# A change to a kernel

A Trainium2 kernel in raw Bass. Each change is traced through the code before it is run; then its result is given, and at the end why.

## The inputs

From the reference program:

~~~python
kernel_name = 'mk_cond_resid_d2_seqx_r8_3fe478'
~~~

The reference program's inputs, by name, type and shape:

~~~text
x: float32 [8, 128, 128]
itok_B_0_8: int32 [8]
itok_B_0_2: int32 [8]
L0_cond_W1: float32 [10, 128, 32]
L0_cond_b1: float32 [10, 32]
L0_cond_W2: float32 [10, 32, 128]
L0_cond_b2: float32 [10, 128]
L0_cond_gamma: float32 [10, 128]
L0_cond_beta: float32 [10, 128]
L1_cond_expert_wi: float32 [4, 128, 512]
L1_cond_expert_wo: float32 [4, 512, 128]
L1_cond_share_wi: float32 [3, 128, 512]
L1_cond_share_wo: float32 [3, 512, 128]
L1_cond_gate_vecs: float32 [3, 4]
L1_cond_gate_w1: float32 [512, 128]
L1_cond_gate_w2: float32 [128, 4]
~~~

## The kernel

This version passes the check below. Lines that stand in the diff are not repeated here, as marked.

~~~python
from contextlib import ExitStack
import concourse.bass as bass
from concourse import mybir
def conditional_residual_mlps(
    nc: bass.Bass,
    x: bass.AP,
    language: bass.AP,
    kind: bass.AP,
    W1: bass.AP,
    b1: bass.AP,
    W2: bass.AP,
    b2: bass.AP,
    gamma: bass.AP,
    beta: bass.AP,
    expert_wi: bass.AP,
    expert_wo: bass.AP,
    share_wi: bass.AP,
    share_wo: bass.AP,
    gate_vecs: bass.AP,
    gate_w1: bass.AP,
    gate_w2: bass.AP,
    out: bass.AP,
):
    f32 = mybir.dt.float32
    f32r = mybir.dt.float32r
    i32 = mybir.dt.int32
    ALU = mybir.AluOpType
    ACT = mybir.ActivationFunctionType
    AX = mybir.AxisListType
    B, S, D = x.shape
    L, _, A = W1.shape
    E, _, F = expert_wi.shape
    SH = share_wi.shape[0]
    T = gate_vecs.shape[0]
    G = SH + 1
    P = 128
    HB = P // A
    NH = B // HB
    HT = HB * S
    FC = F // P
    M = SH + E
    EPS = 1e-5
    assert S == P and D == P and HT == 512 and E == T + 1 and NH == 2 and FC == 4
    ORDER = [[0, 1, 2, 3, 4, 5, 6], [3, 4, 5, 6, 0, 1, 2]]
    RUNS = [(h, m) for h in range(NH) for m in ORDER[h]]
# ... lines 46 to 51 stand in the diff
        def sb(name, shape, dt=f32):
            return ctx.enter_context(nc.sbuf_tensor(name, shape, dt))
        def sem(name):
            return ctx.enter_context(nc.semaphore(name))
        x_in = sb("x_in", [P, B, D])
        lang_p = sb("lang_p", [P, B], i32)
        kind_p = sb("kind_p", [P, B], i32)
        W1s = sb("W1s", [P, B, A])
        W2s = sb("W2s", [P, NH, D])
        b1_l = sb("b1_l", [L, HB, A])
        par_l = sb("par_l", [L, 3, D])
        gv = sb("gv", [P, T, E])
        gw1 = sb("gw1", [P, G, D])
        gw2 = sb("gw2", [P, G])
        w_raw = sb("w_raw", [P, 2, M, F])
        ident = sb("ident", [P, P])
        ones = sb("ones", [P, P])
# ... lines 69 to 92 stand in the diff
        gs = sb("gs", [P, T])
        kind_f = sb("kind_f", [P, B])
        wt = sb("wt", [P, 2, T, B])
        wexp = sb("wexp", [P, E, B])
        gprod = sb("gprod", [P, NH, HB, G])
        gmax = sb("gmax", [P, NH, HB])
        ge = sb("ge", [P, NH, HB, G])
# ... lines 100 to 115 stand in the diff
        s_w1 = [sem(f"s_w1_half{h}") for h in range(NH)]
        s_w2 = [sem(f"s_w2_half{h}") for h in range(NH)]
# ... lines 118 to 131 stand in the diff
        s_h0a = [sem(f"s_h0a{h}") for h in range(NH)]
        s_y = sem("s_y")
        s_xb = sem("s_xb")
# ... lines 135 to 144 stand in the diff
        s_mm1 = sem("s_mm1")
        s_hh = sem("s_hh")
        s_hl = sem("s_hl")
        s_mm2 = sem("s_mm2")
        s_out = sem("s_out")
        s_gvq = sem("s_gvq")
        s_gve = sem("s_gve")
        s_gvp = sem("s_gvp")
        s_wexp = sem("s_wexp")
        s_ga = sem("s_ga")
        s_gp = sem("s_gp")
        s_gl = sem("s_gl")
        s_gd = sem("s_gd")
        s_ge = sem("s_ge")
        s_g = sem("s_g")
        s_comb = sem("s_comb")
        s_ot = sem("s_ot")
        s_o = sem("s_o")
        s_store = sem("s_store")
        s_dve = sem("s_dve")
        s_pool = sem("s_pool")
        def half(h):
            return slice(h * HB, (h + 1) * HB)
        def cols(h):
# ... lines 169 to 174 stand in the diff
        READS[LAST] = HB
        def reads_until(r):
            return sum(READS[:r + 1])
        block = ctx.enter_context(nc.Block())
        @block.sync
        def _(sp):
            sp.dma_start(lang_p[:, :], on_all(language)).then_inc(s_lang, 16)
            sp.dma_start(x_in[:, half(0), :], x[half(0), :, :].rearrange("b s d -> s b d")).then_inc(s_x[0], 16)
            def load_wi(m):
                src = share_wi[m, :, :] if m < SH else expert_wi[m - SH, :, :]
                sp.dma_start(w_raw[:, 0, m, :], src).then_inc(s_wi[m], 16)
            def load_wo(m):
                src = share_wo[m, :, :] if m < SH else expert_wo[m - SH, :, :]
                sp.dma_start(w_raw[:, 1, m, :].rearrange("p (c d) -> p c d", d=D),
                             src.rearrange("(c p) d -> p c d", p=P)).then_inc(s_wo[m], 16)
            def load_adapters(h):
                langs = [sp.value_load(lang_p[0:1, b:b + 1], min_val=0, max_val=L - 1)
                         for b in range(h * HB, (h + 1) * HB)]
                for j, lang in enumerate(langs):
                    sp.dma_start(W1s[:, h * HB + j, :],
                                 W1[bass.ds(lang, 1), :, :].rearrange("l d a -> (l d) a")).then_inc(s_w1[h], 16)
# ... lines 196 to 205 stand in the diff
                load_wi(m)
                load_wo(m)
            sp.dma_start(gw1[:, :, :], gate_w1.rearrange("(i p) d -> p i d", p=P)).then_inc(s_gate, 16)
            sp.dma_start(gw2[:, :], gate_w2).then_inc(s_gate, 16)
            for b in range(B):
                sp.wait_ge(s_o, b + 1)
                sp.dma_start(out[b, :, :], o_sb[:, b, :]).then_inc(s_store, 16)
            sp.wait_ge(s_store, 16 * B)
        @block.gpsimd
        def _(pool):
            chain = [0]
            def link(ins):
                chain[0] += 1
                ins.then_inc(s_pool, 1)
                pool.wait_ge(s_pool, chain[0])
            nc.gpsimd.iota(lang_no[:, :], pattern=[[0, 1]], base=0, channel_multiplier=1,
                           allow_small_or_imprecise_dtypes=True).then_inc(s_langno, 1)
# ... lines 223 to 254 stand in the diff
            pool.wait_ge(s_gvp, 1)
            for k in range(2):
                for t in range(T):
                    dst = wexp[:, E - 1 if k else 0, :] if t == (T - 1) * k else wt[:, k, t, :]
                    link(nc.gpsimd.tensor_scalar(dst, kind_f[:, :], float(t), gq[:, t, t + k:t + k + 1],
                                                 ALU.is_equal, ALU.mult))
            nc.gpsimd.tensor_tensor(wexp[:, 1:E - 1, :], wt[:, 0, 1:T, :], wt[:, 1, 0:T - 1, :],
# ... lines 262 to 295 stand in the diff
                act.wait_ge(s_out, reads_until(r - 1)) if r else None
                nc.scalar.activation(mix[:, 1 + m, cols(h)], acc[r % 2][:, :], ACT.Copy).then_inc(s_out, 1)
# ... lines 298 to 325 stand in the diff
            def link(ins):
# ... lines 327 to 332 stand in the diff
            nc.vector.tensor_scalar(onehot[:, :], lang_f[:, :], lang_no[:, :], None, ALU.is_equal).then_inc(s_onehot, 1)
            def x_transposed(h):
                dve.wait_ge(s_xt, h + 1)
                nc.vector.tensor_copy(xT[:, cols(h)], xt_ps[:, :]).then_inc(s_xtc, 1)
            def adapter_relu(h, js):
                dve.wait_ge(s_h0, h + 1)
                dve.wait_ge(s_zero, 1)
# ... lines 340 to 371 stand in the diff
                nc.vector.tensor_tensor(wl[:, k, m, :], w_raw[:, k, m, :], wh[:, k, m, :].bitcast(f32),
# ... lines 373 to 381 stand in the diff
                dst, src, w = mix[:, 0, seq(b)], acc[r % 2][:, seq(j)], wexp[:, m - SH, b:b + 1]
                if j == 0:
                    dve.wait_ge(s_mm2, (r + 1) * FC)
                    dve.wait_ge(s_out, reads_until(r - 1)) if r else None
                if m == SH:
                    dve.wait_ge(s_wexp, 1)
                    nc.vector.tensor_scalar(dst, src, w, None, ALU.mult).then_inc(s_out, 1)
                else:
                    nc.vector.scalar_tensor_tensor(out=dst, in0=src, scalar=w, in1=dst, op0=ALU.mult,
                                                   op1=ALU.add).then_inc(s_out, 1)
# ... lines 392 to 403 stand in the diff
            def gate_weights(h):
                dve.wait_ge(s_ge, h + 1)
                link(nc.vector.tensor_reduce(gsum[:, h, :], ge[:, h, :, :], AX.X, ALU.add))
                link(nc.vector.reciprocal(grec[:, h, :], gsum[:, h, :]))
# ... lines 408 to 491 stand in the diff
                pe.wait_ge(s_x[h], 16)
                if h:
                    pe.wait_ge(s_xtc, h)
                for j in range(HB):
                    mm = nc.tensor.transpose(xt_ps[:, seq(j)], x_in[:, h * HB + j, :], ident[:, :])
                mm.then_inc(s_xt, 1)
            def adapter_in(h):
                pe.wait_ge(s_xtc, h + 1)
                pe.wait_ge(s_w1[h], 16 * HB)
                if h:
                    pe.wait_ge(s_h0a[h - 1], HB)
                nc.tensor.matmul(w1_ps[:, :], W1s[:, half(h), :], xT[:, cols(h)],
                                 start=True, stop=True).then_inc(s_h0, 1)
            def residual(h):
                if h:
                    pe.wait_ge(s_xtc, NH)
                nc.tensor.matmul(y_ps[h][:, :], ident[:, :], x_in[:, half(h), :], start=True, stop=False,
                                 skip_group_check=True)
                for j in range(HB):
                    nc.tensor.matmul(y_ps[h][:, seq(j)], onehot[:, h * HB + j:h * HB + j + 1].to_broadcast([L, P]),
                                     par_l[:, 0, :], start=False, stop=False, skip_group_check=True)
            def adapter_out(h):
                pe.wait_ge(s_w2[h], 16 * HB)
                pe.wait_ge(s_h0a[h], HB)
                for j in range(HB):
# ... lines 517 to 533 stand in the diff
                if c == 0 and h == 0:
# ... lines 535 to 547 stand in the diff
                nc.tensor.matmul(dst, wh[:, 0, m, w], lo, start=False, stop=True).then_inc(s_mm1, 1)
            def second_product(u):
                r, c = UNITS[u]
                h, m = RUNS[r]
                dst, w = acc[r % 2][:, :], slice(c * P, (c + 1) * P)
# ... lines 553 to 621 stand in the diff
        'L0_cond_beta', 'L1_cond_expert_wi', 'L1_cond_expert_wo', 'L1_cond_share_wi', 'L1_cond_share_wo',
        'L1_cond_gate_vecs', 'L1_cond_gate_w1', 'L1_cond_gate_w2']
def kernel(**inputs):
    import numpy as _np
    import concourse.bacc as _bacc
    from concourse import mybir as _mybir
    from concourse.bass_utils import run_bass_kernel_spmd as _run
    nc = _bacc.Bacc("TRN2", target_bir_lowering=False, num_devices=1)
    arrays, args = {}, []
    for name in _INS:
        a = _np.ascontiguousarray(inputs[name])
        arrays[f"in_{name}_dram"] = a
        args.append(nc.dram_tensor(f"in_{name}_dram", a.shape, _mybir.dt.from_np(a.dtype), kind="ExternalInput").ap())
    shape = inputs['x'].shape
    args.append(nc.dram_tensor("out_0_dram", shape, _mybir.dt.from_np(_np.dtype('float32')),
                               kind="ExternalOutput").ap())
    conditional_residual_mlps(nc, *args)
    r = _run(nc, [arrays], core_ids=[0])
    return r.results[0]["out_0_dram"]
~~~

## The check

Each version is built for the chip and then run in the instruction-level simulator with its race detector on. The run must end, and the outputs must be finite and agree with the reference within bounds. A version can fail by a data race, a semaphore race, a deadlock, NaN or inf, wrong values, a read of memory that it has not written, or a refusal by the build. The simulator fills memory that was never written with NaN and refuses most reads of bytes that still belong to an earlier tile.

## Change 1, to the kernel above

~~~diff
--- before.py
+++ after.py
@@ -46,6 +46,13 @@
     UNITS = [(r, c) for r in range(len(RUNS)) for c in range(FC)]
     LAST = len(RUNS) - 1
     HALF_RUNS = M
+    WARM = 8
+    NBUF = 3
+    AHEAD = NBUF - 1
+    PAIR = 2
+    PAIRS = B // PAIR
+    FIRST = HALF_RUNS * FC + 15
+    RESULTS = [8, 10, 12, 14]
     GATE = 3
     ctx = ExitStack()
     with ctx:
@@ -69,24 +76,27 @@
         lang_no = sb("lang_no", [L, 1])
         lang_f = sb("lang_f", [L, B])
         onehot = sb("onehot", [L, B])
-        b1_c = sb("b1_c", [P, B])
-        par = sb("par", [P, B, 2, D])
+        cols_c = sb("cols_c", [P, 3, B])
+        warm = sb("warm", [P, HT], mybir.dt.bfloat16)
         xT = sb("xT", [P, B * S])
         hbd = sb("hbd", [P, NH, HT])
-        x_beta = sb("x_beta", [P, B, D])
-        yg = sb("yg", [P, B, D])
+        xT_beta = sb("xT_beta", [P, B * S])
+        z = sb("z", [P, B, D])
         stats = sb("stats", [P, B, 6])
         mv = sb("mv", [P, B, 2])
-        minus_half = sb("minus_half", [P, HB])
+        minus_half = sb("minus_half", [P, PAIR])
         ve = sb("ve", [P, B])
         rstd = sb("rstd", [P, B])
-        x1 = sb("x1", [P, B, D])
+        x1T = sb("x1T", [P, B * S])
         x1h = sb("x1h", [P, B * S], f32r)
         x1l = sb("x1l", [P, B * S], f32r)
         wh = sb("wh", [P, 2, M, F], f32r)
         wl = sb("wl", [P, 2, M, F], f32r)
-        hh = sb("hh", [P, 2, HT], f32r)
-        hl = sb("hl", [P, 2, HT], f32r)
+        hh = sb("hh", [P, NBUF, HT], f32r)
+        hl = sb("hl", [P, NBUF, HT], f32r)
+        fh = sb("fh", [P, FC * HB], f32r)
+        fl = sb("fl", [P, FC * HB], f32r)
+        first_out = sb("first_out", [P, HB])
         mix = sb("mix", [P, G, B * S])
         gq = sb("gq", [P, T, E])
         gm = sb("gm", [P, T])
@@ -100,16 +110,24 @@
         gsum = sb("gsum", [P, NH, HB])
         grec = sb("grec", [P, NH, HB])
         g = sb("g", [P, NH, HB, G])
+        prod = sb("prod", [P, G, S])
+        prod2 = sb("prod2", [P, G // 2, S])
+        prod1 = sb("prod1", [P, S])
         comb = sb("comb", [P, B, S])
         o_sb = sb("o_sb", [P, B, D])
         bank = [ctx.enter_context(nc.psum_tensor(f"bank{n}", [P, 512], f32)) for n in range(8)]
-        h_ps = bank[0:2]
-        acc = bank[2:4]
-        xt_ps = bank[4]
-        y_ps = [bank[6], bank[4]]
-        w1_ps = bank[5]
-        x1_ps = bank[7]
-        t_ps = [bank[4], bank[6]]
+        h_ps = bank[0:NBUF]
+        cols_ps = bank[0]
+        acc = bank[3:5]
+        xt_ps = bank[5]
+        w1_ps = bank[6]
+        y_ps = [bank[7], bank[5]]
+        zt_ps = [bank[1:3], [bank[6], bank[5]]]
+        gh_ps = bank[6]
+        gl_ps = bank[7]
+        t_ps = [bank[5], bank[7]]
+        fh_ps = bank[6]
+        fo_ps = bank[7]
         s_lang, s_kind, s_b1in, s_par, s_gv, s_gate = (
             sem(n) for n in ("s_lang", "s_kind", "s_b1in", "s_par", "s_gv", "s_gate"))
         s_x = [sem(f"s_x_half{h}") for h in range(NH)]
@@ -118,14 +136,14 @@
         s_wi = [sem(f"s_wi{m}") for m in range(M)]
         s_wo = [sem(f"s_wo{m}") for m in range(M)]
         s_ident = sem("s_ident")
+        s_gb = sem("s_gb")
         s_ones = sem("s_ones")
         s_langno = sem("s_langno")
         s_zero = sem("s_zero")
         s_onehot = sem("s_onehot")
-        s_b1 = sem("s_b1")
-        s_b1c = sem("s_b1c")
-        s_pb = sem("s_pb")
-        s_pbc = sem("s_pbc")
+        s_warm = sem("s_warm")
+        s_cols = sem("s_cols")
+        s_colsc = sem("s_colsc")
         s_xt = sem("s_xt")
         s_xtc = sem("s_xtc")
         s_h0 = sem("s_h0")
@@ -135,10 +153,11 @@
         s_stat = sem("s_stat")
         s_mv = sem("s_mv")
         s_rstd = sem("s_rstd")
-        s_cent = sem("s_cent")
+        s_z = sem("s_z")
+        s_zt = sem("s_zt")
         s_x1 = sem("s_x1")
-        s_x1t = sem("s_x1t")
         s_x1h = sem("s_x1h")
+        s_fm, s_fh, s_fl, s_fo, s_foc = (sem(n) for n in ("s_fm", "s_fh", "s_fl", "s_fo", "s_foc"))
         s_x1l = sem("s_x1l")
         s_wh = [sem(f"s_wh{m}") for m in range(M)]
         s_wl = [sem(f"s_wl{m}") for m in range(M)]
@@ -169,6 +188,8 @@
             return slice(h * HT, (h + 1) * HT)
         def seq(b):
             return slice(b * S, (b + 1) * S)
+        def pair(n):
+            return slice(n * PAIR * S, (n + 1) * PAIR * S)
         def on_all(row):
             return row.rearrange("(a b) -> a b", a=1).to_broadcast([P, B])
         READS = [1 if m < SH else HB for _, m in RUNS]
@@ -196,10 +217,10 @@
                 for j, lang in enumerate(langs):
                     sp.dma_start(W2s[A * j:A * j + A, h, :],
                                  W2[bass.ds(lang, 1), :, :].rearrange("l a d -> (l a) d")).then_inc(s_w2[h], 16)
+            sp.dma_start(x_in[:, half(1), :], x[half(1), :, :].rearrange("b s d -> s b d")).then_inc(s_x[1], 16)
+            load_wi(0)
             sp.wait_ge(s_lang, 16)
             load_adapters(0)
-            sp.dma_start(x_in[:, half(1), :], x[half(1), :, :].rearrange("b s d -> s b d")).then_inc(s_x[1], 16)
-            load_wi(0)
             load_wo(0)
             load_adapters(1)
             for m in range(1, M):
@@ -223,32 +244,27 @@
             link(nc.gpsimd.memset(ident[:, :], 0.0))
             nc.gpsimd.affine_select(out=ident[:, :], in_=ident[:, :], compare_op=ALU.not_equal, fill=1.0,
                                     base=0, pattern=[[-1, P]], channel_multiplier=1).then_inc(s_ident, 1)
+            pool.dma_start(par_l[:, 1, :], gamma).then_inc(s_gb, 16)
+            pool.dma_start(par_l[:, 2, :], beta).then_inc(s_gb, 16)
             pool.dma_start(gv[:, :, :].rearrange("p t e -> p (t e)"),
                            gate_vecs.rearrange("(o t) e -> o (t e)", o=1).to_broadcast([P, T * E])).then_inc(s_gv, 16)
             pool.dma_start(kind_p[:, :], on_all(kind)).then_inc(s_kind, 16)
-            nc.gpsimd.memset(hbd[:, :, :], 0.0).then_inc(s_zero, 1)
-            nc.gpsimd.memset(ones[:, :], 1.0).then_inc(s_ones, 1)
             link(nc.gpsimd.memset(minus_half[:, :], -0.5))
-            def add_beta(h):
-                pool.wait_ge(s_x[h], 16)
-                pool.wait_ge(s_pbc, HB * (h + 1))
-                nc.gpsimd.tensor_tensor(x_beta[:, half(h), :], x_in[:, half(h), :], par[:, half(h), 1, :],
-                                        ALU.add).then_inc(s_xb, 1)
-            def inverse_deviation(h):
-                pool.wait_ge(s_mv, HB * (h + 1))
-                link(nc.gpsimd.tensor_scalar(ve[:, half(h)], mv[:, half(h), 1], EPS, None, ALU.add))
-                nc.gpsimd.tensor_tensor(rstd[:, half(h)], ve[:, half(h)], minus_half[:, :],
-                                        ALU.pow).then_inc(s_rstd, 1)
+            def inverse_deviation(n):
+                pool.wait_ge(s_mv, PAIR * (n + 1))
+                b = slice(n * PAIR, (n + 1) * PAIR)
+                link(nc.gpsimd.tensor_scalar(ve[:, b], mv[:, b, 1], EPS, None, ALU.add))
+                nc.gpsimd.tensor_tensor(rstd[:, b], ve[:, b], minus_half[:, :], ALU.pow).then_inc(s_rstd, 1)
             def weights_low(m):
                 for k in range(2):
                     pool.wait_ge(s_wh[m], k + 1)
                     nc.gpsimd.tensor_tensor(wl[:, k, m, :], w_raw[:, k, m, :], wh[:, k, m, :].bitcast(f32),
                                             ALU.subtract).then_inc(s_wl[m], 1)
-            add_beta(0)
             inverse_deviation(0)
-            add_beta(1)
             inverse_deviation(1)
             weights_low(1)
+            inverse_deviation(2)
+            inverse_deviation(3)
             weights_low(2)
             pool.wait_ge(s_kind, 16)
             link(nc.gpsimd.tensor_copy(kind_f[:, :], kind_p[:, :]))
@@ -262,34 +278,42 @@
                                     ALU.add).then_inc(s_wexp, 1)
             for m in range(SH, M):
                 weights_low(m)
+            pool.wait_ge(s_g, 1)
+            for b in range(HB):
+                link(nc.gpsimd.tensor_tensor(prod[:, :, :], mix[:, :, seq(b)],
+                                             g[:, 0, b, :].unsqueeze(2).to_broadcast([P, G, S]), ALU.mult))
+                link(nc.gpsimd.tensor_tensor(prod2[:, :, :], prod[:, 0:2, :], prod[:, 2:4, :], ALU.add))
+                link(nc.gpsimd.tensor_tensor(prod1[:, :], prod2[:, 0, :], prod2[:, 1, :], ALU.add))
+                nc.gpsimd.tensor_tensor(comb[:, b, :], prod1[:, :], x1T[:, seq(b)], ALU.add).then_inc(s_comb, 1)
         @block.scalar
         def _(act):
             act.dma_start(b1_l[:, :, :], b1.rearrange("l (r a) -> l r a", r=1).to_broadcast([L, HB, A])).then_inc(s_b1in, 16)
-            for n, v in enumerate((b2, gamma, beta)):
-                act.dma_start(par_l[:, n, :], v).then_inc(s_par, 16)
-            def copy_params(b):
-                act.wait_ge(s_pb, b + 1)
-                nc.scalar.activation(par[:, b, :, :].rearrange("p n d -> p (n d)"), bank[b % 4][:, 0:2 * D],
-                                     ACT.Copy).then_inc(s_pbc, 1)
+            act.dma_start(par_l[:, 0, :], b2).then_inc(s_par, 16)
+            def add_beta(h):
+                act.wait_ge(s_colsc, 1)
+                act.wait_ge(s_xtc, h + 1)
+                for b in range(h * HB, (h + 1) * HB):
+                    nc.scalar.activation(xT_beta[:, seq(b)], xT[:, seq(b)], ACT.Identity,
+                                         bias=cols_c[:, 2, b:b + 1]).then_inc(s_xb, 1)
             def adapter_relu(h, js):
                 act.wait_ge(s_h0, h + 1)
-                act.wait_ge(s_b1c, 1)
+                act.wait_ge(s_colsc, 1)
                 act.wait_ge(s_zero, 1)
                 for j in js:
                     rows = slice(A * j, A * j + A)
                     nc.scalar.activation(hbd[rows, h, seq(j)], w1_ps[rows, seq(j)], ACT.Relu,
-                                         bias=b1_c[rows, h * HB + j:h * HB + j + 1]).then_inc(s_h0a[h], 1)
-            def x1_high(h):
-                act.wait_ge(s_x1t, h + 1)
-                nc.scalar.activation(x1h[:, cols(h)], x1_ps[:, :], ACT.Copy).then_inc(s_x1h, 1)
+                                         bias=cols_c[rows, 0, h * HB + j:h * HB + j + 1]).then_inc(s_h0a[h], 1)
+            def x1_high(n):
+                act.wait_ge(s_x1, n + 1)
+                nc.scalar.activation(x1h[:, pair(n)], x1T[:, pair(n)], ACT.Copy).then_inc(s_x1h, 1)
             def weights_high(m, k):
                 act.wait_ge((s_wi, s_wo)[k][m], 16)
                 nc.scalar.activation(wh[:, k, m, :], w_raw[:, k, m, :], ACT.Copy).then_inc(s_wh[m], 1)
             def hidden_high(u):
                 act.wait_ge(s_mm1, u + 1)
-                if u >= 2:
-                    act.wait_ge(s_mm2, u - 1)
-                nc.scalar.activation(hh[:, u % 2, :], h_ps[u % 2][:, :], ACT.Relu).then_inc(s_hh, 1)
+                if u >= NBUF:
+                    act.wait_ge(s_mm2, u - NBUF + 1)
+                nc.scalar.activation(hh[:, u % NBUF, :], h_ps[u % NBUF][:, :], ACT.Relu).then_inc(s_hh, 1)
             def shared_output(r):
                 h, m = RUNS[r]
                 act.wait_ge(s_mm2, (r + 1) * FC)
@@ -298,28 +322,48 @@
             def gate_exp(h):
                 act.wait_ge(s_gd, h + 1)
                 nc.scalar.activation(ge[:, h, :, :], ge[:, h, :, :], ACT.Exp).then_inc(s_ge, 1)
-            for b in range(HB):
-                copy_params(b)
+            def first_high():
+                act.wait_ge(s_fm, 1)
+                nc.scalar.activation(fh[:, :], fh_ps[:, 0:FC * HB], ACT.Relu).then_inc(s_fh, 1)
+            def first_output():
+                act.wait_ge(s_fo, 1)
+                nc.scalar.activation(first_out[:, :], fo_ps[:, 0:HB], ACT.Copy).then_inc(s_foc, 1)
+            def result(b):
+                act.wait_ge(s_ot, b + 1)
+                nc.scalar.activation(o_sb[:, b, :], t_ps[b % 2][:, 0:S], ACT.Copy).then_inc(s_o, 1)
+            weights_high(0, 0)
+            add_beta(0)
+            adapter_relu(0, (0, 1))
             act.wait_ge(s_gvq, 1)
             nc.scalar.activation(gq[:, :, :], gq[:, :, :], ACT.Exp).then_inc(s_gve, 1)
-            adapter_relu(0, (0, 1))
-            for b in range(HB, B):
-                copy_params(b)
-            weights_high(0, 0)
+            weights_high(0, 1)
+            add_beta(1)
             adapter_relu(1, range(HB))
-            weights_high(0, 1)
             x1_high(0)
+            x1_high(1)
             for u, (r, c) in enumerate(UNITS):
                 hidden_high(u)
-                if u == 2:
-                    x1_high(1)
+                if u == 0:
+                    x1_high(2)
+                if u == 1:
+                    x1_high(3)
                 if r < M - 1 and c in (0, 1):
                     weights_high(r + 1, c)
-                if c == 0 and r and RUNS[r - 1][1] < SH:
+                if c == 2 and r and RUNS[r - 1][1] < SH:
                     shared_output(r - 1)
-                if u == HALF_RUNS * FC + GATE + 1:
+                v = u - HALF_RUNS * FC - GATE
+                if v == 3:
                     gate_exp(0)
-            gate_exp(1)
+                if v in RESULTS:
+                    result(RESULTS.index(v))
+                if u == FIRST + 1:
+                    first_high()
+                if u == FIRST + 3:
+                    first_output()
+                if u == LAST * FC + 3:
+                    gate_exp(1)
+            for b in range(HB, B):
+                result(b)
         @block.vector
         def _(dve):
             chain = [0]
@@ -327,6 +371,9 @@
                 chain[0] += 1
                 ins.then_inc(s_dve, 1)
                 dve.wait_ge(s_dve, chain[0])
+            nc.vector.memset(warm[:, :], 0.0).then_inc(s_warm, 1)
+            nc.vector.memset(hbd[:, :, :], 0.0).then_inc(s_zero, 1)
+            nc.vector.memset(ones[:, :], 1.0).then_inc(s_ones, 1)
             dve.wait_ge(s_lang, 16)
             link(nc.vector.tensor_copy(lang_f[:, :], lang_p[0:L, :]))
             dve.wait_ge(s_langno, 1)
@@ -340,32 +387,36 @@
                 for j in js:
                     rows = slice(A * j, A * j + A)
                     nc.vector.tensor_scalar(hbd[rows, h, seq(j)], w1_ps[rows, seq(j)],
-                                            b1_c[rows, h * HB + j:h * HB + j + 1], 0.0, ALU.add,
+                                            cols_c[rows, 0, h * HB + j:h * HB + j + 1], 0.0, ALU.add,
                                             ALU.max).then_inc(s_h0a[h], 1)
             def norm_stats(h):
                 dve.wait_ge(s_y, h + 1)
-                for j in range(HB):
-                    nc.vector.bn_stats(stats[:, h * HB + j, :], y_ps[h][:, seq(j)]).then_inc(s_stat, 1)
-                for b in range(h * HB, (h + 1) * HB):
-                    dve.wait_ge(s_stat, b + 1)
-                    nc.vector.bn_aggr(mv[:, b, :], stats[:, b, :]).then_inc(s_mv, 1)
-                for j in range(HB):
-                    b = h * HB + j
+                for n in range(2 * h, 2 * h + 2):
+                    for b in range(n * PAIR, (n + 1) * PAIR):
+                        nc.vector.bn_stats(stats[:, b, :], y_ps[h][:, seq(b - h * HB)]).then_inc(s_stat, 1)
+                    for b in range(n * PAIR, (n + 1) * PAIR):
+                        dve.wait_ge(s_stat, b + 1)
+                        nc.vector.bn_aggr(mv[:, b, :], stats[:, b, :]).then_inc(s_mv, 1)
+            def norm_apply(n):
+                h = n // 2
+                dve.wait_ge(s_rstd, n + 1)
+                for b in range(n * PAIR, (n + 1) * PAIR):
                     dve.wait_ge(s_mv, b + 1)
-                    dve.wait_ge(s_pbc, b + 1)
-                    nc.vector.scalar_tensor_tensor(out=yg[:, b, :], in0=y_ps[h][:, seq(j)], scalar=mv[:, b, 0:1],
-                                                   in1=par[:, b, 0, :], op0=ALU.subtract,
-                                                   op1=ALU.mult).then_inc(s_cent, 1)
-            def norm_apply(h):
-                dve.wait_ge(s_rstd, h + 1)
-                dve.wait_ge(s_xb, h + 1)
-                for b in range(h * HB, (h + 1) * HB):
-                    dve.wait_ge(s_cent, b + 1)
-                    nc.vector.scalar_tensor_tensor(out=x1[:, b, :], in0=yg[:, b, :], scalar=rstd[:, b:b + 1],
-                                                   in1=x_beta[:, b, :], op0=ALU.mult, op1=ALU.add).then_inc(s_x1, 1)
-            def x1_low(h):
-                dve.wait_ge(s_x1h, h + 1)
-                nc.vector.tensor_tensor(x1l[:, cols(h)], x1_ps[:, :], x1h[:, cols(h)].bitcast(f32),
+                    nc.vector.tensor_scalar(z[:, b, :], y_ps[h][:, seq(b - h * HB)], mv[:, b, 0:1], rstd[:, b:b + 1],
+                                            ALU.subtract, ALU.mult).then_inc(s_z, 1)
+            def x1_transposed(n):
+                h, k = divmod(n, 2)
+                dve.wait_ge(s_zt, n + 1)
+                dve.wait_ge(s_xb, PAIR * (n + 1))
+                for i in range(PAIR):
+                    b = n * PAIR + i
+                    ins = nc.vector.scalar_tensor_tensor(out=x1T[:, seq(b)], in0=zt_ps[h][k][:, seq(i)],
+                                                         scalar=cols_c[:, 1, b:b + 1], in1=xT_beta[:, seq(b)],
+                                                         op0=ALU.mult, op1=ALU.add)
+                ins.then_inc(s_x1, 1)
+            def x1_low(n):
+                dve.wait_ge(s_x1h, n + 1)
+                nc.vector.tensor_tensor(x1l[:, pair(n)], x1T[:, pair(n)], x1h[:, pair(n)].bitcast(f32),
                                         ALU.subtract).then_inc(s_x1l, 1)
             def weights_low(m, k):
                 dve.wait_ge(s_wh[m], k + 1)
@@ -373,9 +424,14 @@
                                         ALU.subtract).then_inc(s_wl[m], 1)
             def hidden_low(u):
                 dve.wait_ge(s_hh, u + 1)
-                nc.vector.scalar_tensor_tensor(out=hl[:, u % 2, :], in0=h_ps[u % 2][:, :], scalar=0.0,
-                                               in1=hh[:, u % 2, :].bitcast(f32), op0=ALU.max,
+                nc.vector.scalar_tensor_tensor(out=hl[:, u % NBUF, :], in0=h_ps[u % NBUF][:, :], scalar=0.0,
+                                               in1=hh[:, u % NBUF, :].bitcast(f32), op0=ALU.max,
                                                op1=ALU.subtract).then_inc(s_hl, 1)
+            def first_low():
+                dve.wait_ge(s_fh, 1)
+                nc.vector.scalar_tensor_tensor(out=fl[:, :], in0=fh_ps[:, 0:FC * HB], scalar=0.0,
+                                               in1=fh[:, :].bitcast(f32), op0=ALU.max,
+                                               op1=ALU.subtract).then_inc(s_fl, 1)
             def expert_output(r, j):
                 h, m = RUNS[r]
                 b = h * HB + j
@@ -392,12 +448,12 @@
             def gate_products(h):
                 dve.wait_ge(s_ga, h + 1)
                 nc.vector.scalar_tensor_tensor(out=gprod[:, h, :, :],
-                                               in0=w1_ps[:, 0:HB].unsqueeze(2).to_broadcast([P, HB, G]), scalar=0.0,
+                                               in0=gh_ps[:, 0:HB].unsqueeze(2).to_broadcast([P, HB, G]), scalar=0.0,
                                                in1=gw2[:, :].unsqueeze(1).to_broadcast([P, HB, G]), op0=ALU.max,
                                                op1=ALU.mult).then_inc(s_gp, 1)
             def gate_shift(h):
                 dve.wait_ge(s_gl, h + 1)
-                logits = x1_ps[:, 0:HB * G].rearrange("p (b g) -> p b g", g=G)
+                logits = gl_ps[:, 0:HB * G].rearrange("p (b g) -> p b g", g=G)
                 link(nc.vector.tensor_reduce(gmax[:, h, :], logits, AX.X, ALU.max))
                 nc.vector.tensor_tensor(ge[:, h, :, :], logits, gmax[:, h, :].unsqueeze(2).to_broadcast([P, HB, G]),
                                         ALU.subtract).then_inc(s_gd, 1)
@@ -408,84 +464,78 @@
                 nc.vector.tensor_tensor(g[:, h, :, :], ge[:, h, :, :], grec[:, h, :].unsqueeze(2).to_broadcast([P, HB, G]),
                                         ALU.mult).then_inc(s_g, 1)
                 dve.wait_ge(s_g, h + 1)
-            def mixture(b, from_psum=None):
-                h, j = divmod(b, HB)
-                w = g[:, h, j, :]
-                dst = comb[:, b, :]
-                link(nc.vector.tensor_scalar(dst, mix[:, 0, seq(b)], w[:, 0:1], None, ALU.mult))
-                for i in range(1, G):
-                    ins = nc.vector.scalar_tensor_tensor(out=dst, in0=mix[:, i, seq(b)], scalar=w[:, i:i + 1], in1=dst,
-                                                         op0=ALU.mult, op1=ALU.add)
-                    if i < G - 1:
-                        link(ins)
-                ins.then_inc(s_comb, 1)
-            def result(b):
-                dve.wait_ge(s_ot, b + 1)
-                nc.vector.tensor_tensor(o_sb[:, b, :], t_ps[b % 2][:, 0:S], x1[:, b, :], ALU.add).then_inc(s_o, 1)
+            def mixture_term(i, bs, src=None):
+                for b in bs:
+                    h, j = divmod(b, HB)
+                    ins = nc.vector.scalar_tensor_tensor(
+                        out=comb[:, b, :], in0=mix[:, i, seq(b)] if src is None else src[:, seq(j)],
+                        scalar=g[:, h, j, i:i + 1], in1=comb[:, b, :] if i else x1T[:, seq(b)],
+                        op0=ALU.mult, op1=ALU.add)
+                    if i == G - 1:
+                        ins.then_inc(s_comb, 1)
+                if i < G - 1:
+                    link(ins)
+            dve.wait_ge(s_xt, 1)
             x_transposed(0)
-            dve.wait_ge(s_b1, 1)
-            nc.vector.tensor_copy(b1_c[:, :], x1_ps[:, 0:B]).then_inc(s_b1c, 1)
-            dve.wait_ge(s_b1c, 1)
+            dve.wait_ge(s_cols, 1)
+            nc.vector.tensor_copy(cols_c[:, :, :].rearrange("p n b -> p (n b)"), cols_ps[:, 0:3 * B]).then_inc(s_colsc, 1)
+            x_transposed(1)
+            dve.wait_ge(s_colsc, 1)
+            adapter_relu(0, (2, 3))
             dve.wait_ge(s_gv, 16)
             link(nc.vector.tensor_scalar(gv[:, :, :], gv[:, :, :], 10.0, None, ALU.mult))
             link(nc.vector.tensor_reduce(gm[:, :], gv[:, :, :], AX.X, ALU.max))
             nc.vector.tensor_tensor(gq[:, :, :], gv[:, :, :], gm[:, :].unsqueeze(2).to_broadcast([P, T, E]),
                                     ALU.subtract).then_inc(s_gvq, 1)
-            adapter_relu(0, (2, 3))
-            x_transposed(1)
             norm_stats(0)
+            weights_low(0, 0)
             norm_apply(0)
-            weights_low(0, 0)
+            norm_apply(1)
+            x1_transposed(0)
+            x1_transposed(1)
             x1_low(0)
+            x1_low(1)
             weights_low(0, 1)
+            norm_stats(1)
             for u, (r, c) in enumerate(UNITS):
                 hidden_low(u)
                 if u == 0:
-                    norm_stats(1)
+                    norm_apply(2)
+                    norm_apply(3)
                 if u == 1:
-                    norm_apply(1)
+                    x1_transposed(2)
+                    x1_transposed(3)
                 if u == 3:
-                    x1_low(1)
+                    x1_low(2)
                 if u == 4:
+                    x1_low(3)
+                if u == 5:
                     dve.wait_ge(s_gve, 1)
                     link(nc.vector.tensor_reduce(gs[:, :], gq[:, :, :], AX.X, ALU.add))
                     link(nc.vector.reciprocal(gm[:, :], gs[:, :]))
                     nc.vector.tensor_tensor(gq[:, :, :], gq[:, :, :], gm[:, :].unsqueeze(2).to_broadcast([P, T, E]),
                                             ALU.mult).then_inc(s_gvp, 1)
-                if r and RUNS[r - 1][1] >= SH and c in (0, 1):
-                    for j in (2 * c, 2 * c + 1):
+                if r and RUNS[r - 1][1] >= SH and c in (1, 2):
+                    for j in (2 * c - 2, 2 * c - 1):
                         expert_output(r - 1, j)
                 v = u - HALF_RUNS * FC - GATE
-                if v == 0:
+                if v == 1:
                     gate_products(0)
-                if v == 1:
+                if v == 2:
                     gate_shift(0)
-                if v == 2:
+                if v == 4:
                     gate_weights(0)
-                if 3 <= v < 3 + HB:
-                    mixture(v - 3)
-                if 5 <= v < 5 + HB:
-                    result(v - 5)
+                if u == FIRST + 1:
+                    first_low()
+                if u == LAST * FC + 2:
+                    gate_products(1)
+                if u == LAST * FC + 3:
+                    gate_shift(1)
+            gate_weights(1)
+            for i in range(G - 1):
+                mixture_term(i, range(HB, B))
             dve.wait_ge(s_mm2, len(UNITS))
-            nc.vector.tensor_copy(mix[:, G - 1, cols(1)][:, 0:HT:S], acc[LAST % 2][:, 0:HT:S]).then_inc(s_out, HB)
-            gate_products(1)
-            gate_shift(1)
-            gate_weights(1)
-            for b in range(HB, B):
-                h, j = divmod(b, HB)
-                w = g[:, h, j, :]
-                dst = comb[:, b, :]
-                link(nc.vector.tensor_scalar(dst, mix[:, 0, seq(b)], w[:, 0:1], None, ALU.mult))
-                for i in range(1, G):
-                    src = mix[:, i, seq(b)] if i < G - 1 else acc[LAST % 2][:, seq(j)]
-                    ins = nc.vector.scalar_tensor_tensor(out=dst, in0=src, scalar=w[:, i:i + 1], in1=dst,
-                                                         op0=ALU.mult, op1=ALU.add)
-                    if i < G - 1:
-                        link(ins)
-                ins.then_inc(s_comb, 1)
-                if b > HB:
-                    result(b - 1)
-            result(B - 1)
+            mixture_term(G - 1, range(HB, B), acc[LAST % 2])
         @block.tensor
         def _(pe):
             def transpose_x(h):
@@ -517,17 +567,14 @@
                     mm = nc.tensor.matmul(y_ps[h][:, seq(j)], hbd[:, h, seq(j)], W2s[:, h, :],
                                           start=False, stop=(j == HB - 1), skip_group_check=True)
                 mm.then_inc(s_y, 1)
-            def params(b):
-                if b >= 4:
-                    pe.wait_ge(s_pbc, b - 3)
-                nc.tensor.matmul(bank[b % 4][:, 0:2 * D], onehot[:, b:b + 1].to_broadcast([L, P]),
-                                 par_l[:, 1:3, :].rearrange("l n d -> l (n d)"), start=True, stop=True).then_inc(s_pb, 1)
-            def transpose_x1(h):
-                pe.wait_ge(s_x1l, h) if h else pe.wait_ge(s_b1c, 1)
-                for j in range(HB):
-                    pe.wait_ge(s_x1, h * HB + j + 1)
-                    mm = nc.tensor.transpose(x1_ps[:, seq(j)], x1[:, h * HB + j, :], ident[:, :])
-                mm.then_inc(s_x1t, 1)
+            def transpose_z(n):
+                h, k = divmod(n, 2)
+                pe.wait_ge(s_z, PAIR * (n + 1))
+                if n == 2:
+                    pe.wait_ge(s_h0a[1], HB)
+                for i in range(PAIR):
+                    mm = nc.tensor.transpose(zt_ps[h][k][:, seq(i)], z[:, n * PAIR + i, :], ident[:, :])
+                mm.then_inc(s_zt, 1)
             def first_product(u):
                 r, c = UNITS[u]
                 h, m = RUNS[r]
@@ -535,13 +582,11 @@
                     pe.wait_ge(s_wh[m], 2)
                     pe.wait_ge(s_wl[m], 2)
                 if c == 0 and r == h * HALF_RUNS:
-                    pe.wait_ge(s_x1h, h + 1)
-                    pe.wait_ge(s_x1l, h + 1)
-                if u < 2:
-                    pe.wait_ge(s_pbc, B)
-                else:
-                    pe.wait_ge(s_hl, u - 1)
-                dst, w = h_ps[u % 2][:, :], slice(c * P, (c + 1) * P)
+                    pe.wait_ge(s_x1h, 2 * (h + 1))
+                    pe.wait_ge(s_x1l, 2 * (h + 1))
+                if u >= NBUF:
+                    pe.wait_ge(s_hl, u - NBUF + 1)
+                dst, w = h_ps[u % NBUF][:, :], slice(c * P, (c + 1) * P)
                 hi, lo = x1h[:, cols(h)], x1l[:, cols(h)]
                 nc.tensor.matmul(dst, wh[:, 0, m, w], hi, start=True, stop=False)
                 nc.tensor.matmul(dst, wl[:, 0, m, w], hi, start=False, stop=False)
@@ -553,69 +598,97 @@
                 pe.wait_ge(s_hh, u + 1)
                 if c == 0 and r >= 2:
                     pe.wait_ge(s_out, reads_until(r - 2))
-                nc.tensor.matmul(dst, wh[:, 1, m, w], hh[:, u % 2, :], start=(c == 0), stop=False)
-                nc.tensor.matmul(dst, wl[:, 1, m, w], hh[:, u % 2, :], start=False, stop=False)
+                nc.tensor.matmul(dst, wh[:, 1, m, w], hh[:, u % NBUF, :], start=(c == 0), stop=False)
+                nc.tensor.matmul(dst, wl[:, 1, m, w], hh[:, u % NBUF, :], start=False, stop=False)
                 pe.wait_ge(s_hl, u + 1)
-                nc.tensor.matmul(dst, wh[:, 1, m, w], hl[:, u % 2, :], start=False,
+                nc.tensor.matmul(dst, wh[:, 1, m, w], hl[:, u % NBUF, :], start=False,
                                  stop=(c == FC - 1)).then_inc(s_mm2, 1)
-            def gate_hidden(h, terms, first, last):
-                for i in terms:
-                    mm = nc.tensor.matmul(w1_ps[:, 0:HB], gw1[:, i, :], mix[:, i, cols(h)][:, 0:HT:S],
-                                          start=first and i == terms[0], stop=last and i == terms[-1])
-                if last:
-                    mm.then_inc(s_ga, 1)
+            def first_tokens_in():
+                h, m = RUNS[LAST]
+                hi, lo = (v[:, cols(h)][:, 0:HT:S] for v in (x1h, x1l))
+                for c in range(FC):
+                    dst, w = fh_ps[:, c * HB:(c + 1) * HB], slice(c * P, (c + 1) * P)
+                    nc.tensor.matmul(dst, wh[:, 0, m, w], hi, start=True, stop=False)
+                    nc.tensor.matmul(dst, wl[:, 0, m, w], hi, start=False, stop=False)
+                    mm = nc.tensor.matmul(dst, wh[:, 0, m, w], lo, start=False, stop=True)
+                mm.then_inc(s_fm, 1)
+            def first_tokens_out():
+                h, m = RUNS[LAST]
+                pe.wait_ge(s_fl, 1)
+                pe.wait_ge(s_o, HB)
+                for c in range(FC):
+                    n, w = slice(c * HB, (c + 1) * HB), slice(c * P, (c + 1) * P)
+                    nc.tensor.matmul(fo_ps[:, 0:HB], wh[:, 1, m, w], fh[:, n], start=(c == 0), stop=False)
+                    nc.tensor.matmul(fo_ps[:, 0:HB], wl[:, 1, m, w], fh[:, n], start=False, stop=False)
+                    mm = nc.tensor.matmul(fo_ps[:, 0:HB], wh[:, 1, m, w], fl[:, n], start=False, stop=(c == FC - 1))
+                mm.then_inc(s_fo, 1)
+            def gate_hidden(h):
+                for i in range(G):
+                    v = first_out[:, :] if h and i == G - 1 else mix[:, i, cols(h)][:, 0:HT:S]
+                    mm = nc.tensor.matmul(gh_ps[:, 0:HB], gw1[:, i, :], v, start=(i == 0), stop=(i == G - 1))
+                mm.then_inc(s_ga, 1)
             def gate_logits(h):
                 pe.wait_ge(s_gp, h + 1)
-                nc.tensor.matmul(x1_ps[:, 0:HB * G], ones[:, :], gprod[:, h, :, :].rearrange("p b g -> p (b g)"),
+                nc.tensor.matmul(gl_ps[:, 0:HB * G], ones[:, :], gprod[:, h, :, :].rearrange("p b g -> p (b g)"),
                                  start=True, stop=True).then_inc(s_gl, 1)
             def transpose_result(b):
                 pe.wait_ge(s_comb, b + 1)
                 if b >= 2:
                     pe.wait_ge(s_o, b - 1)
                 nc.tensor.transpose(t_ps[b % 2][:, 0:S], comb[:, b, :], ident[:, :]).then_inc(s_ot, 1)
+            pe.wait_ge(s_warm, 1)
+            for _ in range(WARM):
+                nc.tensor.matmul(bank[0][:, :], warm[:, 0:P], warm[:, :], start=True, stop=True)
             pe.wait_ge(s_ident, 1)
             transpose_x(0)
             pe.wait_ge(s_onehot, 1)
             pe.wait_ge(s_b1in, 16)
-            nc.tensor.matmul(x1_ps[:, 0:B], b1_l[:, :, :].rearrange("l r a -> l (r a)"), onehot[:, :],
-                             start=True, stop=True).then_inc(s_b1, 1)
-            pe.wait_ge(s_par, 48)
+            nc.tensor.matmul(cols_ps[:, 0:B], b1_l[:, :, :].rearrange("l r a -> l (r a)"), onehot[:, :],
+                             start=True, stop=True)
+            pe.wait_ge(s_gb, 32)
+            for n in (1, 2):
+                mm = nc.tensor.matmul(cols_ps[:, n * B:(n + 1) * B], par_l[:, n, :], onehot[:, :],
+                                      start=True, stop=True)
+            mm.then_inc(s_cols, 1)
+            transpose_x(1)
+            pe.wait_ge(s_par, 16)
             residual(0)
-            for b in range(HB):
-                params(b)
             adapter_in(0)
-            transpose_x(1)
+            residual(1)
             adapter_out(0)
-            for b in range(HB, B):
-                params(b)
             adapter_in(1)
-            residual(1)
+            transpose_z(0)
+            transpose_z(1)
             adapter_out(1)
-            transpose_x1(0)
-            first_product(0)
+            for u in range(AHEAD):
+                first_product(u)
             for u, (r, c) in enumerate(UNITS):
-                if u + 1 < len(UNITS):
-                    first_product(u + 1)
+                if u + AHEAD < len(UNITS):
+                    first_product(u + AHEAD)
                 second_product(u)
-                if u == 2:
-                    transpose_x1(1)
+                if u == 0:
+                    transpose_z(2)
+                    transpose_z(3)
                 v = u - HALF_RUNS * FC - GATE
                 if v == 0:
                     pe.wait_ge(s_gate, 32)
                     pe.wait_ge(s_ones, 1)
                     pe.wait_ge(s_out, reads_until(HALF_RUNS - 1))
-                    gate_hidden(0, range(G), True, True)
+                    gate_hidden(0)
                 if v == 1:
                     gate_logits(0)
-                if 4 <= v < 4 + HB:
-                    transpose_result(v - 4)
+                if v in RESULTS:
+                    transpose_result(RESULTS.index(v))
+                if u == FIRST:
+                    first_tokens_in()
+                if u == FIRST + 2:
+                    first_tokens_out()
+                if u == LAST * FC + 1:
+                    pe.wait_ge(s_foc, 1)
+                    pe.wait_ge(s_out, reads_until(LAST - 1))
+                    gate_hidden(1)
                 if u == LAST * FC + 2:
-                    pe.wait_ge(s_gp, 1)
-                    pe.wait_ge(s_out, reads_until(LAST - 1))
-                    gate_hidden(1, range(G - 1), True, False)
-            pe.wait_ge(s_out, reads_until(LAST))
-            gate_hidden(1, range(G - 1, G), False, True)
-            gate_logits(1)
+                    gate_logits(1)
             for b in range(HB, B):
                 transpose_result(b)
 _INS = ['x', 'itok_B_0_8', 'itok_B_0_2', 'L0_cond_W1', 'L0_cond_b1', 'L0_cond_W2', 'L0_cond_b2', 'L0_cond_gamma',
~~~

### Trace

1. The diff, hunk by hunk.
 - Constants: `NBUF = 3`, `AHEAD = 2`, `PAIR = 2`, `FIRST`, `RESULTS`.
 - SBUF: `cols_c`, `warm`, `xT_beta`, `z`, `x1T`, `fh`, `fl`, `first_out`, `prod*` added. `par`, `x_beta`, `yg`, `x1`, `b1_c` removed. `hh` and `hl` go to three slots.
 - PSUM: all eight banks renamed. `h_ps` 0-2, `cols_ps` 0, `acc` 3-4, `xt_ps` 5, `w1_ps` 6, `y_ps` 7 and 5, `zt_ps` 1, 2, 6, 5.
 - Semaphores: `s_gb`, `s_warm`, `s_cols`, `s_colsc`, `s_z`, `s_zt`, `s_fm` to `s_foc` added. `s_b1`, `s_pb`, `s_cent`, `s_x1t` and others removed.
 - Sync: the second half of x and `load_wi(0)` move ahead of the adapter loads.
 - Pool: gamma and beta DMAs arrive, memsets leave, `inverse_deviation` works on pairs, and a mixture for half 0 is added.
 - ACT: `add_beta`, `x1_high` per pair, first-token outputs, `result`.
 - DVE: memsets, normalisation by pairs, transposed x1, mixture terms.
 - PE: warm-up, column parameters, `transpose_z`, depth-three products, first tokens, gates.

2. Does bank 0 get overwritten too early? The eight warm matmuls and the three column matmuls are all on PE, whose matmuls complete in program order by the Trainium skill (TensorE page). DVE copies `cols_ps[:, 0:3 * B]`, 24 columns, and raises `s_colsc`. `first_product(0)` reuses bank 0 after `pe.wait_ge(s_x1l, 2 * (h + 1))`, value 2. DVE raises that after it has itself waited on `s_colsc`. Closed.

3. Are the column parameters complete? `pe.wait_ge(s_gb, 32)` covers both Pool DMAs of gamma and beta. `s_par` now carries b2 alone, so 16 is right. `s_b1in` and `s_onehot` are waited for ahead of the first column matmul. Each of the three matmuls is a start-and-stop group on disjoint columns, so a cleared written-bit loses no accumulation. Closed.

4. Does the first half get through? PE runs `transpose_x(0)`, the columns, then `transpose_x(1)`, which needs `s_xtc` 1. DVE gives that before it waits on `s_cols`. `residual(0)` uses bank 7 and `adapter_in(0)` bank 6. `residual(1)` takes bank 5 after `s_xtc` 2, and DVE's second copy is reached without any wait on the adapters. ACT does rows 0-63 and DVE rows 64-127 of bank 6: A is 32, so the quadrants differ. `s_h0a[0]` reaches 4 and `s_y` reaches 1.

 DVE's `norm_stats(0)` brings `s_mv` to 4. Pool's `inverse_deviation(0)` and `(1)` need 2 and 4, so `s_rstd` reaches 2. `norm_apply(0)` and `(1)` bring `s_z` to 4, and PE transposes into banks 1 and 2. `s_xb` is 4 after `add_beta(0)`, so `x1_transposed(0)` and `(1)` run and `s_x1` becomes 2. ACT's `x1_high(0)` and `(1)` make `s_x1h` 2, and `x1_low` makes `s_x1l` 2. ACT has reached these after `adapter_relu(1, range(HB))`, which needs `s_h0` 2 from `adapter_in(1)`, issued ahead of the z transposes. The first half closes.

5. Can the product slots collide? `first_product(0)`, `(1)`, `(2)` use banks 0, 1, 2. Banks 1 and 2 were last read by `x1_transposed(0)` and `(1)`, ahead of `x1_low` on DVE, and PE has seen `s_x1l` 2. Unit 3 returns to bank 0 and waits for `s_hl` 1, raised by the last reader of unit 0. `hidden_high(3)` waits for `s_mm2` 1, which frees `hh` slot 0. Closed.

6. Does the second half get through while the loop starts? `norm_stats(1)` runs on DVE before the loop once `s_y` is 2, so `s_mv` reaches 8. The next need is `s_rstd` 3. Its sole source is Pool's `inverse_deviation(2)`, and the order there reads `inverse_deviation(1)`, `weights_low(1)`, `inverse_deviation(2)`. Pool must therefore finish `weights_low(1)` first, which opens with `pool.wait_ge(s_wh[m], k + 1)`: `s_wh[1]` at 1, then 2.

7. Who raises `s_wh[1]`? Only ACT's `weights_high(1, k)`. Before the loop ACT calls `weights_high(0, 0)` and `weights_high(0, 1)`, both for index 0. In the loop the call is `weights_high(r + 1, c)`, first with r = 0, c = 0, at u = 0. At that trip the lines stand in this order: `hidden_high(u)`, then `if u == 0: x1_high(2)`, then the weights. `x1_high(2)` opens with `act.wait_ge(s_x1, n + 1)`, value 3. Can `s_x1` be 3 by then?

8. Values when ACT arrives: `s_x1` is 2. The third increment is from `x1_transposed(2)`, at u = 1 in DVE's loop. DVE reaches it after `hidden_low(0)`, `norm_apply(2)`, `norm_apply(3)` and `hidden_low(1)`. `norm_apply(2)` waits for `s_rstd` 3. The chain:
 - ACT in `x1_high(2)` wants `s_x1` 3 from DVE.
 - DVE in `norm_apply(2)` wants `s_rstd` 3 from Pool.
 - Pool in `weights_low(1)` wants `s_wh[1]` 1 from ACT, whose instruction lies behind `x1_high(2)`.

 Could any engine pass its wait? Each wait stands in that engine's own instruction stream, and no other printed line raises these three semaphores. `inverse_deviation(2)` lies behind a wait on the one Pool stream. ACT cannot reach `weights_high(1, 0)`, whose data `s_wi[1]` has no bearing. The cycle does not depend on timing.

9. Does PE offer a way out? At u = 0 it issues `second_product(0)` and then `transpose_z(2)`, which wants `s_z` 6 from the same stuck `norm_apply(2)`. It joins the wait.

10. Would something fail sooner? Pool's new compute instructions touch SBUF only. The bf16 warm matmul writes one fp32 bank of 512 columns after `s_warm`. `hbd` is zeroed on DVE and guarded by `s_zero` on both relu paths. SBUF growth is small, since `par` goes as the new buffers come. The late parts (first tokens, gates, half-0 mixture) lie past the stall.

11. Weighing: the early stage is ordered, and the cycle of step 8 is met at the first unit on every schedule. The forecast is a hang among ACT, DVE and Pool, with PE waiting behind them.

Verdict before the run: it deadlocks (chance of passing: 3 in 100).

### Result

The version deadlocked.

~~~text
DeadlockException: Deadlock detected!
simulate(): machine quiescent with 20 timeline(s) still parked — deadlock:
  core 0 I-193: parked on SemWait { wait: SyncWait { sync_type: semaphore, id: 186, ant_name: Some("s_o"), wait_mode: sem_ge_imm, wait_value: Some(1), wait_reg: None }, receive_overhead_ns: 0 }
  core 0 I-232: parked on SemWait { wait: SyncWait { sync_type: semaphore, id: 156, ant_name: Some("s_wh1"), wait_mode: sem_ge_imm, wait_value: Some(1), wait_reg: None }, receive_overhead_ns: 35 }
  core 0 I-350: parked on SemWait { wait: SyncWait { sync_type: semaphore, id: 147, ant_name: Some("s_x1"), wait_mode: sem_ge_imm, wait_value: Some(3), wait_reg: None }, receive_overhead_ns: 8 }
[cut]
~~~

## Trying a fix

Step 8 found it: the cut message shows ACT's `s_x1` 3 and Pool's `s_wh1` 1. Reordering Pool alone leaves a second cycle: DVE's `hidden_low(1)` precedes `x1_transposed(2)` and needs `s_hh` 2 from behind `x1_high(2)`. Moving ACT's calls to units 2 and 3 opens both.

~~~diff
--- before.py
+++ after.py
@@ -344,7 +344,7 @@
             for u, (r, c) in enumerate(UNITS):
                 hidden_high(u)
-                if u == 0:
+                if u == 2:
                     x1_high(2)
-                if u == 1:
+                if u == 3:
                     x1_high(3)
                 if r < M - 1 and c in (0, 1):
~~~

ACT now raises `s_hh` to 2 and `s_wh[1]` to 2 using only products issued early. Pool then supplies `s_rstd` 3 and 4, and DVE reaches `x1_transposed(2)`. `x1_high(2)` and `(3)` still precede DVE's `x1_low` calls at units 3 and 4. No count or buffer changes. The remaining risk is a fault in the late gate and first-token parts, which the stall hid; their waits appear ordered. Chance of passing: 88 in 100.

The patched version passed the check.

The pass confirms that moving ACT's two calls opens both cycles and that the late parts run in this order; the patched version was not run on a chip. It cures the fault and adds no wait. It gives up the early placing of `x1_high(2)` and `x1_high(3)`, and Pool's `weights_low(1)` still stands before `inverse_deviation(2)`. Moving that Pool work too would loosen the order; no run tested either ACT move alone.

## Why change 1 failed

The rule comes from the code: an engine cannot issue an instruction that stands behind an unmet wait in its own stream. The earlier kernel kept clear of it with `inverse_deviation(1)` before `weights_low(1)` and `x1_high(1)` at `if u == 2:`. A chip would hang too (not run): the Trainium skill's debugging page names unsatisfiable semaphore waits as a usual cause.

The trace in hindsight. The forecast was right. Steps 6 to 8 decided it: the Pool order, the ACT order at u = 0, and the three values. Step 8 lists `hidden_low(1)` on DVE's path but does not follow its wait for `s_hh` 2, so it misses the cycle between ACT and DVE that needs no Pool. The failing run does not test the late gates and first tokens that step 10 leaves past the stall; the pass of the patched version, which leaves those lines alone, settles them.

To carry over. When an engine's stream gains a wait placed ahead of work that others need, follow the producer of that wait through every instruction before it on its own engine, and look for one that needs the waiting engine's later lines. After one cycle is found, check the remaining waits on that path for another.
